# A change to a kernel

A Trainium2 kernel in Tile for eight cores. Each change is traced through the code before it is run; then its result is given, and at the end why.

## The reference

~~~python
import numpy as np
import jax
import jax.numpy as jnp
def _softmax(x, axis=-1):
    return jax.nn.softmax(x, axis=axis)
def _gelu(x):
    return jax.nn.gelu(x, approximate=True)
def _silu(x):
    return jax.nn.silu(x)
def _sigmoid(x):
    return jax.nn.sigmoid(x)
def _layernorm(x, axis=-1, eps=1e-5):
    m = jnp.mean(x, axis=axis, keepdims=True)
    v = jnp.var(x, axis=axis, keepdims=True)
    return (x - m) / jnp.sqrt(v + eps)
def _scatter_add(tgt, idx, src, axis=0):
    return tgt.at[idx].add(src)
def _segment_sum(src, seg, n):
    return jax.ops.segment_sum(src, seg, n)
kernel_name = 'mk_conv_preact_d1_conv_nchw256_20b66c'
def setup_float32(seed: int = 0):
    np.random.seed(seed)
    _w = jnp.asarray
    def _rec_inputs():
        import jax
        import jax.numpy as jnp
        _gk = jax.random.key(0)
        x = -2.928e-05 + 0.1 * jax.random.normal(jax.random.fold_in(_gk, 1), (4, 256, 64, 64), jnp.float32)
        return x
    x = _rec_inputs()
    def _L0_conv_setup():
        import jax, jax.numpy as jnp
        import numpy as np
        B, C, H, W = (4, 256, 64, 64)
        CI = C // 2
        EPS = 1e-05
        key = jax.random.key(0)
        ks = jax.random.split(key, 3)
        return {'x': jax.random.normal(ks[0], (B, C, H, W), dtype=jnp.float32) * 0.1, 'g_w': jax.random.normal(ks[1], (CI, C), dtype=jnp.float32) * 0.05, 'g_b': jnp.zeros((CI,), dtype=jnp.float32), 'W_w': jax.random.normal(ks[2], (C, CI), dtype=jnp.float32) * 0.05, 'W_b': jnp.zeros((C,), dtype=jnp.float32), 'gamma': jnp.ones((C,), dtype=jnp.float32), 'beta': jnp.zeros((C,), dtype=jnp.float32)}
    _L0_conv_all = _L0_conv_setup()
    _L0_conv_in = {k: v for k, v in _L0_conv_all.items() if k in ('g_w', 'g_b', 'W_w', 'W_b', 'gamma', 'beta', )}
    del _L0_conv_all
    return {
        "x": x,
        "L0_conv_g_w": _L0_conv_in["g_w"],
        "L0_conv_g_b": _L0_conv_in["g_b"],
        "L0_conv_W_w": _L0_conv_in["W_w"],
        "L0_conv_W_b": _L0_conv_in["W_b"],
        "L0_conv_gamma": _L0_conv_in["gamma"],
        "L0_conv_beta": _L0_conv_in["beta"],
    }
def reference_float32(x, L0_conv_g_w, L0_conv_g_b, L0_conv_W_w, L0_conv_W_b, L0_conv_gamma, L0_conv_beta):
    import jax
    import jax.numpy as jnp
    def _L0_conv_ref(x, g_w, g_b, W_w, W_b, gamma, beta):
        import jax, jax.numpy as jnp
        import numpy as np
        B, C, H, W = (4, 256, 64, 64)
        CI = C // 2
        EPS = 1e-05
        b, c, h, w = x.shape
        n = h * w
        ci = g_w.shape[0]
        g_x = jnp.einsum('oc,bchw->bohw', g_w, x) + g_b[None, :, None, None]
        g_x = g_x.reshape(b, ci, n).transpose(0, 2, 1)
        theta = x.reshape(b, c, n).transpose(0, 2, 1)
        phi = x.reshape(b, c, n)
        f = jnp.einsum('bnc,bcm->bnm', theta, phi)
        attn = jax.nn.softmax(f, axis=-1)
        y = jnp.einsum('bnm,bmc->bnc', attn, g_x)
        y = y.transpose(0, 2, 1).reshape(b, ci, h, w)
        wy = jnp.einsum('oc,bchw->bohw', W_w, y) + W_b[None, :, None, None]
        mean = wy.mean(axis=(0, 2, 3))
        var = wy.var(axis=(0, 2, 3))
        wy = (wy - mean[None, :, None, None]) * jax.lax.rsqrt(var[None, :, None, None] + EPS)
        wy = wy * gamma[None, :, None, None] + beta[None, :, None, None]
        return wy + x
    def _gn(v, G=32, eps=1e-5):
        B_, C_, H_, W_ = v.shape
        g = v.reshape(B_, G, C_ // G, H_, W_)
        m = jnp.mean(g, axis=(2, 3, 4), keepdims=True)
        s = jnp.var(g, axis=(2, 3, 4), keepdims=True)
        return ((g - m) / jnp.sqrt(s + eps)).reshape(v.shape)
    def _ln_c(v, eps=1e-6):
        m = jnp.mean(v, axis=1, keepdims=True)
        s = jnp.var(v, axis=1, keepdims=True)
        return (v - m) / jnp.sqrt(s + eps)
    def _ln_t(v, eps=1e-5):
        m = jnp.mean(v, axis=-1, keepdims=True)
        s = jnp.var(v, axis=-1, keepdims=True)
        return (v - m) / jnp.sqrt(s + eps)
    def _to_tokens(v):
        B_, C_, H_, W_ = v.shape
        return v.reshape(B_, C_, H_ * W_).transpose(0, 2, 1)
    def _from_tokens(t, like):
        B_, C_, H_, W_ = like.shape
        return t.transpose(0, 2, 1).reshape(B_, C_, H_, W_)
    x = x + _L0_conv_ref(_gn(x), L0_conv_g_w, L0_conv_g_b, L0_conv_W_w, L0_conv_W_b, L0_conv_gamma, L0_conv_beta)
    return x
_drawn_inputs = setup_float32
def setup_float32(seed=0):
    import zlib
    import numpy as np
    out = dict(_drawn_inputs(seed))
    spreads = {'L0_conv_g_b': (0.0, 0.1),
     'L0_conv_W_b': (0.0, 0.1),
     'L0_conv_gamma': (1.0, 0.2),
     'L0_conv_beta': (0.0, 0.1)}
    factors = {}
    for name, (base, spread) in spreads.items():
        noise = np.random.default_rng([zlib.crc32(name.encode()), seed]).standard_normal(out[name].shape)
        drawn = base * np.exp(spread * noise) if base else spread * noise
        out[name] = jnp.asarray(drawn.astype(out[name].dtype))
    for name, factor in factors.items():
        out[name] = (out[name] * factor).astype(out[name].dtype)
    return out
def setup_inputs():
    return {k: jnp.asarray(v).astype(jnp.bfloat16) for k, v in setup_float32(0).items()}
def reference(**inputs):
    out = reference_float32(**{k: v.astype(jnp.float32) for k, v in inputs.items()})
    return jax.tree.map(lambda v: v.astype(jnp.bfloat16), out)
~~~

## The kernel

This version passes the check below.

~~~python
import numpy as np
import concourse.bass as bass
from concourse import mybir
F32 = mybir.dt.float32
BF = mybir.dt.bfloat16
AF = mybir.ActivationFunctionType
ALU = mybir.AluOpType
AX = mybir.AxisListType
PS = bass.MemoryType.PSUM
NP = 4096
NQ = 2048
def input_shard_spec():
    return {}
def kernel(tc, ins, outs):
    nc = tc.nc
    x, out = ins["x"], outs[0]
    xv = x.rearrange("b (h p) y w -> p b h (y w)", p=128)
    ov = out.rearrange("b (h p) y w -> p b h (y w)", p=128)
    consts = np.zeros((128, 256), np.float32)
    consts[:, :128] = np.eye(128)
    consts[:, 128:] = (np.arange(128)[:, None] // 8 == np.arange(128)[None, :] // 8) / 8.0
    cten = nc.inline_tensor(consts, name="consts")
    with tc.tile_pool(name="keep", bufs=1) as kp, tc.tile_pool(name="wk", bufs=3) as wk, \
            tc.tile_pool(name="sm", bufs=4) as sm, \
            tc.tile_pool(name="pf", bufs=2, space=PS) as pf, \
            tc.tile_pool(name="pa", bufs=2, space=PS) as pa, \
            tc.tile_pool(name="pm", bufs=1, space=PS) as pm:
        pid = nc.sync.partition_id()
        batch = pid // 2
        half = pid % 2
        xs = kp.tile([128, 2, NP], BF, name="xs")
        for s in range(4):
            off = ((half + s // 2) % 2) * 2048 + (s % 2) * 1024
            nc.sync.dma_start(out=xs[:, :, s * 1024:(s + 1) * 1024],
                              in_=xv[:, bass.ds(batch, 1), :, bass.ds(off, 1024)])
        cs = kp.tile([128, 256], F32, name="cs")
        nc.scalar.dma_start(out=cs[:], in_=cten[:])
        gwr = kp.tile([128, 256], BF, name="gwr")
        nc.scalar.dma_start(out=gwr[:], in_=ins["L0_conv_g_w"][:, :])
        wwr = kp.tile([128, 2, 128], BF, name="wwr")
        nc.scalar.dma_start(out=wwr[:], in_=ins["L0_conv_W_w"].rearrange("(h p) c -> p h c", p=128))
        gb2 = kp.tile([128, 2, 2], BF, name="gb2")
        nc.scalar.dma_start(out=gb2[:, 0, :], in_=ins["L0_conv_gamma"].rearrange("(h p) -> p h", p=128))
        nc.scalar.dma_start(out=gb2[:, 1, :], in_=ins["L0_conv_beta"].rearrange("(h p) -> p h", p=128))
        idb = kp.tile([128, 128], BF, name="idb")
        nc.vector.tensor_copy(idb[:], cs[:, :128])
        ones = kp.tile([128, 1], F32, name="ones")
        nc.vector.memset(ones[:], 1.0)
        mh = kp.tile([128, 2], F32, name="mh")
        nc.vector.memset(mh[:], -0.5)
        st = kp.tile([128, 2, 8, 6], F32, name="st")
        for k in range(8):
            for h in range(2):
                nc.vector.bn_stats(st[:, h, k, :], xs[:, h, k * 512:(k + 1) * 512])
        mv = kp.tile([128, 2, 2], F32, name="mv")
        for h in range(2):
            nc.vector.bn_aggr(mv[:, h, :], st[:, h].rearrange("p k s -> p (k s)"))
            nc.vector.scalar_tensor_tensor(mv[:, h, 1:2], mv[:, h, 0:1], mv[:, h, 0:1], mv[:, h, 1:2], op0=ALU.mult, op1=ALU.add)
        pg = pm.tile([128, 512], F32, name="misc", tag="misc")
        nc.tensor.matmul(pg[:, :4], cs[:, 128:256], mv[:].rearrange("p h s -> p (h s)"), start=True, stop=True)
        gm = kp.tile([128, 2, 2], F32, name="gm")
        nc.vector.tensor_copy(gm[:].rearrange("p h s -> p (h s)"), pg[:, :4])
        ab = kp.tile([128, 2, 2], F32, name="ab")
        va = kp.tile([128, 2], F32, name="va")
        nc.vector.tensor_tensor(va[:], gm[:, :, 0], gm[:, :, 0], ALU.mult)
        nc.vector.tensor_tensor(va[:], gm[:, :, 1], va[:], ALU.subtract)
        nc.vector.tensor_scalar(va[:], va[:], 1e-5, None, op0=ALU.add)
        nc.gpsimd.tensor_tensor(ab[:, 0, :], va[:], mh[:], ALU.pow)
        nc.vector.scalar_tensor_tensor(ab[:, 1, :], gm[:, :, 0], -1.0, ab[:, 0, :], op0=ALU.mult, op1=ALU.mult)
        u = kp.tile([128, 2, NP], BF, name="u")
        for k in range(4):
            for h in range(2):
                sl = slice(k * 1024, (k + 1) * 1024)
                nc.vector.tensor_scalar(u[:, h, sl], xs[:, h, sl], ab[:, 0, h:h + 1], ab[:, 1, h:h + 1], op0=ALU.mult, op1=ALU.add)
        gwT = kp.tile([128, 2, 128], BF, name="gwT")
        WT = kp.tile([128, 2, 128], BF, name="WT")
        WTf = kp.tile([128, 2, 128], F32, name="WTf")
        for h in range(2):
            pt = pm.tile([128, 512], F32, name="misc", tag="misc")
            ptb = pt[:].bitcast(BF)
            nc.tensor.transpose(ptb[:, :128], gwr[:, h * 128:(h + 1) * 128], idb[:])
            nc.tensor.transpose(ptb[:, 128:256], wwr[:, h, :], idb[:])
            nc.vector.tensor_copy(gwT[:, h, :], ptb[:, :128])
            nc.vector.tensor_copy(WT[:, h, :], ptb[:, 128:256])
            nc.vector.tensor_copy(WTf[:, h, :], ptb[:, 128:256])
        gk = kp.tile([128, 32, 132], BF, name="gk")
        nc.vector.memset(gk[:, :, 128:129], 1.0)
        for kk in range(8):
            pt = pm.tile([128, 512], F32, name="misc", tag="misc")
            for j in range(4):
                k = kk * 4 + j
                for h in range(2):
                    nc.tensor.matmul(pt[:, j * 128:(j + 1) * 128], u[:, h, k * 128:(k + 1) * 128], gwT[:, h, :], start=(h == 0), stop=(h == 1))
            nc.scalar.copy(gk[:, kk * 4:kk * 4 + 4, :128], pt[:].rearrange("p (j c) -> p j c", j=4))
        yT = kp.tile([128, NQ], BF, name="yT")
        pG = pm.tile([128, 512], F32, name="pG")
        for t in range(16):
            qs = slice(t * 128, (t + 1) * 128)
            acc = [pa.tile([128, 512], F32, name="acc", tag="acc") for _ in range(2)]
            nm = sm.tile([128, 4], F32, name="nm")
            for c in range(4):
                f = pf.tile([128, 1024], F32, name="f", tag="f")
                for n in range(2):
                    for h in range(2):
                        cs_ = c * 1024 + n * 512
                        nc.tensor.matmul(f[:, n * 512:(n + 1) * 512], u[:, h, qs], u[:, h, cs_:cs_ + 512], start=(h == 0), stop=(h == 1))
                nc.vector.tensor_reduce(nm[:, c:c + 1], f[:], axis=AX.X, op=ALU.max, negate=True)
                e = wk.tile([128, 1024], BF, name="e")
                nc.scalar.activation(e[:], f[:], AF.Exp, bias=nm[:, c:c + 1])
                et = wk.tile([128, 8, 128], BF, name="et")
                nc.sync.dma_start_transpose(out=et[:], in_=e[:])
                for j in range(8):
                    nc.tensor.matmul(acc[c // 2][:, (c % 2) * 256:(c % 2) * 256 + 129], et[:, j, :], gk[:, c * 8 + j, :129], start=(j == 0), stop=(j == 7))
            nmx = sm.tile([128, 1], F32, name="nmx")
            nc.vector.tensor_reduce(nmx[:], nm[:], axis=AX.X, op=ALU.min)
            ek = sm.tile([128, 4], F32, name="ek")
            nc.scalar.activation(ek[:], nm[:], AF.Exp, bias=nmx[:], scale=-1.0)
            yn = wk.tile([128, 132], F32, name="yn")
            nc.vector.tensor_scalar(yn[:, :129], acc[0][:, :129], ek[:, 0:1], None, op0=ALU.mult)
            for c in range(1, 4):
                nc.vector.scalar_tensor_tensor(yn[:, :129], acc[c // 2][:, (c % 2) * 256:(c % 2) * 256 + 129], ek[:, c:c + 1], yn[:, :129], op0=ALU.mult, op1=ALU.add)
            rd = sm.tile([128, 1], F32, name="rd")
            nc.vector.reciprocal(rd[:], yn[:, 128:129])
            y = wk.tile([128, 132], BF, name="y")
            nc.vector.tensor_scalar(y[:, :128], yn[:, :128], rd[:], None, op0=ALU.mult)
            nc.vector.memset(y[:, 128:129], 1.0)
            nc.tensor.matmul(pG[:, :129], y[:, :128], y[:, :129], start=(t == 0), stop=(t == 15))
            pt = pm.tile([128, 512], F32, name="misc", tag="misc")
            ptb = pt[:].bitcast(BF)
            nc.tensor.transpose(ptb[:, :128], y[:, :128], idb[:])
            nc.vector.tensor_copy(yT[:, qs], ptb[:, :128])
        gmsg = kp.tile([128, 136], F32, name="gmsg")
        nc.vector.memset(gmsg[:], 0.0)
        nc.vector.tensor_copy(gmsg[:, :129], pG[:, :129])
        nc.vector.tensor_copy(gmsg[:, 129:133], ab[:].rearrange("p s h -> p (s h)"))
        gall = kp.tile([128, 8, 136], F32, name="gall")
        yall = kp.tile([128, 8, NQ], BF, name="yall")
        with tc.collective(replica_groups=[list(range(8))], shared_outs=[gall[:], yall[:]], sems=2) as cc:
            r0, r1 = cc.sems
            cc.remote_dma_broadcast_einops(gall[:], gmsg[:], remote_sem=r0, repeat="R p f -> S p R f")
            cc.remote_dma_broadcast_einops(yall[:], yT[:], remote_sem=r1, repeat="R p f -> S p R f")
            cc.wait_inc(r0, 16, acquire=[gall[:]])
            cc.wait_inc(r1, 16, acquire=[yall[:]])
        Gs = kp.tile([128, 129], F32, name="Gs")
        nc.vector.tensor_reduce(Gs[:], gall[:, :, :129].rearrange("p r f -> p f r"), axis=AX.X, op=ALU.add)
        nc.vector.tensor_scalar(Gs[:], Gs[:], 1.0 / (4 * NP), None, op0=ALU.mult)
        pt = pm.tile([128, 512], F32, name="misc", tag="misc")
        nc.tensor.matmul(pt[:, :256], Gs[:, :128], WTf[:].rearrange("p h o -> p (h o)"), start=True, stop=True)
        pr = kp.tile([128, 256], F32, name="pr")
        nc.vector.tensor_tensor(pr[:], pt[:, :256], WTf[:].rearrange("p h o -> p (h o)"), ALU.mult)
        pt = pm.tile([128, 512], F32, name="misc", tag="misc")
        for h in range(2):
            nc.tensor.matmul(pt[:, h:h + 1], pr[:, h * 128:(h + 1) * 128], ones[:], start=True, stop=True)
            nc.tensor.matmul(pt[:, 2 + h:3 + h], WTf[:, h, :], Gs[:, 128:129], start=True, stop=True)
        em = kp.tile([128, 4], F32, name="em")
        nc.vector.tensor_copy(em[:], pt[:, :4])
        vr = kp.tile([128, 2], F32, name="vr")
        nc.vector.tensor_tensor(vr[:], em[:, 2:4], em[:, 2:4], ALU.mult)
        nc.vector.tensor_tensor(vr[:], em[:, 0:2], vr[:], ALU.subtract)
        sc = kp.tile([128, 2], F32, name="sc")
        nc.vector.tensor_scalar(vr[:], vr[:], 1e-5, None, op0=ALU.add)
        nc.gpsimd.tensor_tensor(sc[:], vr[:], mh[:], ALU.pow)
        nc.vector.tensor_tensor(sc[:], sc[:], gb2[:, 0, :], ALU.mult)
        tb = kp.tile([128, 2], F32, name="tb")
        nc.vector.tensor_tensor(tb[:], sc[:], em[:, 2:4], ALU.mult)
        nc.vector.tensor_tensor(tb[:], gb2[:, 1, :], tb[:], ALU.subtract)
        for b in range(4):
            for h in range(2):
                A = sm.tile([128, 2], F32, name="A")
                nc.vector.tensor_scalar(A[:, 0:1], gall[:, 2 * b, 129 + h:130 + h], 1.0, None, op0=ALU.add)
                nc.vector.tensor_tensor(A[:, 1:2], gall[:, 2 * b, 131 + h:132 + h], tb[:, h:h + 1], ALU.add)
                for q in range(4):
                    xr = wk.tile([128, 1024], BF, name="xr")
                    nc.sync.dma_start(out=xr[:], in_=xv[:, b, h, q * 1024:(q + 1) * 1024])
                    nc.vector.tensor_scalar(xr[:], xr[:], A[:, 0:1], A[:, 1:2], op0=ALU.mult, op1=ALU.add)
                    f = pf.tile([128, 1024], F32, name="f", tag="f")
                    for n in range(2):
                        nc.tensor.matmul(f[:, n * 512:(n + 1) * 512], WT[:, h, :], yall[:, 2 * b + q // 2, (q % 2) * 1024 + n * 512:(q % 2) * 1024 + n * 512 + 512], start=True, stop=True)
                    o = wk.tile([128, 1024], BF, name="o")
                    nc.vector.scalar_tensor_tensor(o[:], f[:], sc[:, h:h + 1], xr[:], op0=ALU.mult, op1=ALU.add)
                    nc.scalar.dma_start(out=ov[:, b, h, q * 1024:(q + 1) * 1024], in_=o[:])
~~~

## The check

Each version is built for the chip and then run in the instruction-level simulator with its race detector on. The run must end, and the outputs must be finite and agree with the reference within bounds. A version can fail by a data race, a semaphore race, a deadlock, NaN or inf, wrong values, a read of memory that it has not written, or a refusal by the build. The simulator fills memory that was never written with NaN and refuses most reads of bytes that still belong to an earlier tile. Tile gives a tile its slot at its first write; tiles of one tag take their slots in the order in which the code first writes them, while other ready work may be reordered; a deadlock over slots is found when the kernel is built.

## Change 1, to the kernel above

~~~diff
--- before.py
+++ after.py
@@ -1,14 +1,18 @@
 import numpy as np
 import concourse.bass as bass
 from concourse import mybir
+from concourse.libnrt import get_dma_mask_from_physical, logical_to_physical_core_id, PhysicalAddress
 F32 = mybir.dt.float32
 BF = mybir.dt.bfloat16
 AF = mybir.ActivationFunctionType
 ALU = mybir.AluOpType
 AX = mybir.AxisListType
 PS = bass.MemoryType.PSUM
+POOL = mybir.EngineType.Pool
 NP = 4096
-NQ = 2048
+NTOT = 4 * NP
+S_SH, T_SH, N_MID = 46.0, -34.0, 256.0
+DIRECT = {0: [0, 1, 4, 5], 1: [1, 4, 5], 2: [2, 3, 6, 7], 3: [3, 6, 7], 4: [6, 7], 5: [6, 7], 6: [], 7: []}
 def input_shard_spec():
     return {}
 def kernel(tc, ins, outs):
@@ -16,24 +20,32 @@
     x, out = ins["x"], outs[0]
     xv = x.rearrange("b (h p) y w -> p b h (y w)", p=128)
     ov = out.rearrange("b (h p) y w -> p b h (y w)", p=128)
-    consts = np.zeros((128, 256), np.float32)
-    consts[:, :128] = np.eye(128)
-    consts[:, 128:] = (np.arange(128)[:, None] // 8 == np.arange(128)[None, :] // 8) / 8.0
+    consts = np.zeros((128, 5, 128), np.float32)
+    consts[:, 0] = np.eye(128)
+    avg = (np.arange(128)[:, None] // 8 == np.arange(128)[None, :] // 8) / 8.0
+    consts[:, 1] = avg
+    consts[:, 2] = avg / 4
+    consts[:, 3] = avg / 4096
+    consts[:, 4] = -0.5
     cten = nc.inline_tensor(consts, name="consts")
-    with tc.tile_pool(name="keep", bufs=1) as kp, tc.tile_pool(name="wk", bufs=3) as wk, \
+    with tc.tile_pool(name="keep", bufs=1) as kp, tc.tile_pool(name="wk", bufs=2) as wk, \
             tc.tile_pool(name="sm", bufs=4) as sm, \
             tc.tile_pool(name="pf", bufs=2, space=PS) as pf, \
-            tc.tile_pool(name="pa", bufs=2, space=PS) as pa, \
-            tc.tile_pool(name="pm", bufs=1, space=PS) as pm:
+            tc.tile_pool(name="pa", bufs=4, space=PS) as pa:
+        def ftile():
+            return pf.tile([128, 1024], F32, name="f", tag="f")
+        def atile():
+            return pa.tile([128, 512], F32, name="acc", tag="acc")
         pid = nc.sync.partition_id()
         batch = pid // 2
         half = pid % 2
+        nhalf = (pid + 1) % 2
+        offs = [half * 2048, half * 2048 + 1024, nhalf * 1024 + 1024, nhalf * 3072]
         xs = kp.tile([128, 2, NP], BF, name="xs")
-        for s in range(4):
-            off = ((half + s // 2) % 2) * 2048 + (s % 2) * 1024
-            nc.sync.dma_start(out=xs[:, :, s * 1024:(s + 1) * 1024],
-                              in_=xv[:, bass.ds(batch, 1), :, bass.ds(off, 1024)])
-        cs = kp.tile([128, 256], F32, name="cs")
+        for g in range(4):
+            nc.sync.dma_start(out=xs[:, :, g * 1024:(g + 1) * 1024],
+                              in_=xv[:, bass.ds(batch, 1), :, bass.ds(offs[g], 1024)])
+        cs = kp.tile([128, 5, 128], F32, name="cs")
         nc.scalar.dma_start(out=cs[:], in_=cten[:])
         gwr = kp.tile([128, 256], BF, name="gwr")
         nc.scalar.dma_start(out=gwr[:], in_=ins["L0_conv_g_w"][:, :])
@@ -42,140 +54,252 @@
         gb2 = kp.tile([128, 2, 2], BF, name="gb2")
         nc.scalar.dma_start(out=gb2[:, 0, :], in_=ins["L0_conv_gamma"].rearrange("(h p) -> p h", p=128))
         nc.scalar.dma_start(out=gb2[:, 1, :], in_=ins["L0_conv_beta"].rearrange("(h p) -> p h", p=128))
+        xr = kp.tile([128, 3, 2, NP], BF, name="xr")
         idb = kp.tile([128, 128], BF, name="idb")
-        nc.vector.tensor_copy(idb[:], cs[:, :128])
+        nc.vector.tensor_copy(idb[:], cs[:, 0])
+        mhalf = kp.tile([128, 128], BF, name="mhalf")
+        nc.vector.tensor_copy(mhalf[:], cs[:, 4])
         ones = kp.tile([128, 1], F32, name="ones")
         nc.vector.memset(ones[:], 1.0)
+        oneb = kp.tile([128, 1], BF, name="oneb")
+        nc.vector.memset(oneb[:], 1.0)
         mh = kp.tile([128, 2], F32, name="mh")
         nc.vector.memset(mh[:], -0.5)
-        st = kp.tile([128, 2, 8, 6], F32, name="st")
-        for k in range(8):
-            for h in range(2):
-                nc.vector.bn_stats(st[:, h, k, :], xs[:, h, k * 512:(k + 1) * 512])
-        mv = kp.tile([128, 2, 2], F32, name="mv")
-        for h in range(2):
-            nc.vector.bn_aggr(mv[:, h, :], st[:, h].rearrange("p k s -> p (k s)"))
-            nc.vector.scalar_tensor_tensor(mv[:, h, 1:2], mv[:, h, 0:1], mv[:, h, 0:1], mv[:, h, 1:2], op0=ALU.mult, op1=ALU.add)
-        pg = pm.tile([128, 512], F32, name="misc", tag="misc")
-        nc.tensor.matmul(pg[:, :4], cs[:, 128:256], mv[:].rearrange("p h s -> p (h s)"), start=True, stop=True)
-        gm = kp.tile([128, 2, 2], F32, name="gm")
-        nc.vector.tensor_copy(gm[:].rearrange("p h s -> p (h s)"), pg[:, :4])
-        ab = kp.tile([128, 2, 2], F32, name="ab")
-        va = kp.tile([128, 2], F32, name="va")
-        nc.vector.tensor_tensor(va[:], gm[:, :, 0], gm[:, :, 0], ALU.mult)
-        nc.vector.tensor_tensor(va[:], gm[:, :, 1], va[:], ALU.subtract)
-        nc.vector.tensor_scalar(va[:], va[:], 1e-5, None, op0=ALU.add)
-        nc.gpsimd.tensor_tensor(ab[:, 0, :], va[:], mh[:], ALU.pow)
-        nc.vector.scalar_tensor_tensor(ab[:, 1, :], gm[:, :, 0], -1.0, ab[:, 0, :], op0=ALU.mult, op1=ALU.mult)
-        u = kp.tile([128, 2, NP], BF, name="u")
-        for k in range(4):
-            for h in range(2):
-                sl = slice(k * 1024, (k + 1) * 1024)
-                nc.vector.tensor_scalar(u[:, h, sl], xs[:, h, sl], ab[:, 0, h:h + 1], ab[:, 1, h:h + 1], op0=ALU.mult, op1=ALU.add)
+        wbias = kp.tile([128, 1], F32, name="wbias")
+        nc.vector.memset(wbias[:], T_SH - N_MID / 2)
         gwT = kp.tile([128, 2, 128], BF, name="gwT")
         WT = kp.tile([128, 2, 128], BF, name="WT")
         WTf = kp.tile([128, 2, 128], F32, name="WTf")
         for h in range(2):
-            pt = pm.tile([128, 512], F32, name="misc", tag="misc")
+            pt = atile()
             ptb = pt[:].bitcast(BF)
             nc.tensor.transpose(ptb[:, :128], gwr[:, h * 128:(h + 1) * 128], idb[:])
             nc.tensor.transpose(ptb[:, 128:256], wwr[:, h, :], idb[:])
             nc.vector.tensor_copy(gwT[:, h, :], ptb[:, :128])
             nc.vector.tensor_copy(WT[:, h, :], ptb[:, 128:256])
             nc.vector.tensor_copy(WTf[:, h, :], ptb[:, 128:256])
+        st = kp.tile([128, 10, 6], F32, name="st")
+        sa = kp.tile([128, 3, 2], F32, name="sa")
+        for g in range(4):
+            for k in range(2):
+                c0 = g * 1024 + k * 512
+                nc.vector.bn_stats(st[:, g * 2 + k, :], xs[:, 0, c0:c0 + 512])
+                if g == 3:
+                    nc.vector.bn_stats(st[:, 8 + k, :], xs[:, 1, c0:c0 + 512])
+            if g < 3:
+                junk = wk.tile([128, 1024], BF, name="junk", tag="o", bufs=3)
+                sl = slice(g * 1024, (g + 1) * 1024)
+                nc.scalar.activation(junk[:], xs[:, 1, sl], AF.Identity, accum_out=sa[:, g, 0:1])
+                junk = wk.tile([128, 1024], BF, name="junk", tag="o", bufs=3)
+                nc.scalar.activation(junk[:], xs[:, 1, sl], AF.Square, accum_out=sa[:, g, 1:2])
+        mv = kp.tile([128, 2, 2], F32, name="mv")
+        nc.vector.bn_aggr(mv[:, 0, :], st[:, 0:8].rearrange("p k s -> p (k s)"))
+        nc.vector.bn_aggr(mv[:, 1, :], st[:, 8:10].rearrange("p k s -> p (k s)"))
+        msq = kp.tile([128, 2, 1], F32, name="msq")
+        nc.vector.tensor_tensor(msq[:], mv[:, :, 0:1], mv[:, :, 0:1], ALU.mult)
+        nc.vector.tensor_tensor(mv[:, :, 1:2], mv[:, :, 1:2], msq[:], ALU.add)
+        pg = atile()
+        nc.tensor.matmul(pg[:, 0:2], cs[:, 1], mv[:, 0, :], start=True, stop=True)
+        for g in range(3):
+            nc.tensor.matmul(pg[:, 2:4], cs[:, 3], sa[:, g, :], start=(g == 0), stop=False)
+        nc.tensor.matmul(pg[:, 2:4], cs[:, 2], mv[:, 1, :], start=False, stop=True)
+        gm = kp.tile([128, 2, 2], F32, name="gm")
+        nc.vector.tensor_copy(gm[:].rearrange("p h s -> p (h s)"), pg[:, :4])
+        ab = kp.tile([128, 2, 2], F32, name="ab")
+        va = kp.tile([128, 2], F32, name="va")
+        nc.vector.tensor_tensor(va[:], gm[:, :, 0], gm[:, :, 0], ALU.mult)
+        nc.vector.scalar_tensor_tensor(va[:], gm[:, :, 1], 1e-5, va[:], op0=ALU.add, op1=ALU.subtract)
+        nc.gpsimd.tensor_tensor(ab[:, 0, :], va[:], mh[:], ALU.pow)
+        nc.vector.scalar_tensor_tensor(ab[:, 1, :], gm[:, :, 0], -1.0, ab[:, 0, :], op0=ALU.mult, op1=ALU.mult)
+        UP = kp.tile([128, 16384], BF, name="UP")
+        u = UP[:, 0:8192].rearrange("p (h n) -> p h n", h=2)
+        phr = UP[:, 8192:16384].bitcast(F32)
+        rb = kp.tile([128, 32], F32, name="rb")
+        nn = kp.tile([128, 32], F32, name="nn")
+        wcol = kp.tile([128, 32], F32, name="wcol")
         gk = kp.tile([128, 32, 132], BF, name="gk")
-        nc.vector.memset(gk[:, :, 128:129], 1.0)
-        for kk in range(8):
-            pt = pm.tile([128, 512], F32, name="misc", tag="misc")
-            for j in range(4):
-                k = kk * 4 + j
+        for g in (0, 2, 1, 3):
+            sl = slice(g * 1024, (g + 1) * 1024)
+            for h in range(2):
+                nc.vector.tensor_scalar(u[:, h, sl], xs[:, h, sl], ab[:, 0, h:h + 1], ab[:, 1, h:h + 1], op0=ALU.mult, op1=ALU.add)
+            u2 = wk.tile([128, 2, 1024], BF, name="u2", tag="fs")
+            nc.scalar.activation(u2[:], u[:, :, sl], AF.Square)
+            pn = atile()
+            for k in range(8):
                 for h in range(2):
-                    nc.tensor.matmul(pt[:, j * 128:(j + 1) * 128], u[:, h, k * 128:(k + 1) * 128], gwT[:, h, :], start=(h == 0), stop=(h == 1))
-            nc.scalar.copy(gk[:, kk * 4:kk * 4 + 4, :128], pt[:].rearrange("p (j c) -> p j c", j=4))
-        yT = kp.tile([128, NQ], BF, name="yT")
-        pG = pm.tile([128, 512], F32, name="pG")
-        for t in range(16):
-            qs = slice(t * 128, (t + 1) * 128)
-            acc = [pa.tile([128, 512], F32, name="acc", tag="acc") for _ in range(2)]
-            nm = sm.tile([128, 4], F32, name="nm")
-            for c in range(4):
-                f = pf.tile([128, 1024], F32, name="f", tag="f")
-                for n in range(2):
+                    nc.tensor.matmul(pn[:, k:k + 1], u2[:, h, k * 128:(k + 1) * 128], oneb[:], start=(h == 0), stop=(h == 1))
+            ts = slice(g * 8, (g + 1) * 8)
+            nc.vector.tensor_copy(nn[:, ts], pn[:, :8])
+            nc.vector.tensor_scalar(rb[:, ts], pn[:, :8], -0.5, S_SH, op0=ALU.mult, op1=ALU.add)
+            nc.scalar.activation(wcol[:, ts], nn[:, ts], AF.Exp, bias=wbias[:], scale=0.5)
+            if g < 3:
+                f = ftile()
+                for k in range(2):
                     for h in range(2):
-                        cs_ = c * 1024 + n * 512
-                        nc.tensor.matmul(f[:, n * 512:(n + 1) * 512], u[:, h, qs], u[:, h, cs_:cs_ + 512], start=(h == 0), stop=(h == 1))
-                nc.vector.tensor_reduce(nm[:, c:c + 1], f[:], axis=AX.X, op=ALU.max, negate=True)
-                e = wk.tile([128, 1024], BF, name="e")
-                nc.scalar.activation(e[:], f[:], AF.Exp, bias=nm[:, c:c + 1])
-                et = wk.tile([128, 8, 128], BF, name="et")
-                nc.sync.dma_start_transpose(out=et[:], in_=e[:])
-                for j in range(8):
-                    nc.tensor.matmul(acc[c // 2][:, (c % 2) * 256:(c % 2) * 256 + 129], et[:, j, :], gk[:, c * 8 + j, :129], start=(j == 0), stop=(j == 7))
-            nmx = sm.tile([128, 1], F32, name="nmx")
-            nc.vector.tensor_reduce(nmx[:], nm[:], axis=AX.X, op=ALU.min)
-            ek = sm.tile([128, 4], F32, name="ek")
-            nc.scalar.activation(ek[:], nm[:], AF.Exp, bias=nmx[:], scale=-1.0)
-            yn = wk.tile([128, 132], F32, name="yn")
-            nc.vector.tensor_scalar(yn[:, :129], acc[0][:, :129], ek[:, 0:1], None, op0=ALU.mult)
-            for c in range(1, 4):
-                nc.vector.scalar_tensor_tensor(yn[:, :129], acc[c // 2][:, (c % 2) * 256:(c % 2) * 256 + 129], ek[:, c:c + 1], yn[:, :129], op0=ALU.mult, op1=ALU.add)
-            rd = sm.tile([128, 1], F32, name="rd")
-            nc.vector.reciprocal(rd[:], yn[:, 128:129])
-            y = wk.tile([128, 132], BF, name="y")
-            nc.vector.tensor_scalar(y[:, :128], yn[:, :128], rd[:], None, op0=ALU.mult)
-            nc.vector.memset(y[:, 128:129], 1.0)
-            nc.tensor.matmul(pG[:, :129], y[:, :128], y[:, :129], start=(t == 0), stop=(t == 15))
-            pt = pm.tile([128, 512], F32, name="misc", tag="misc")
-            ptb = pt[:].bitcast(BF)
-            nc.tensor.transpose(ptb[:, :128], y[:, :128], idb[:])
-            nc.vector.tensor_copy(yT[:, qs], ptb[:, :128])
-        gmsg = kp.tile([128, 136], F32, name="gmsg")
-        nc.vector.memset(gmsg[:], 0.0)
-        nc.vector.tensor_copy(gmsg[:, :129], pG[:, :129])
-        nc.vector.tensor_copy(gmsg[:, 129:133], ab[:].rearrange("p s h -> p (s h)"))
-        gall = kp.tile([128, 8, 136], F32, name="gall")
-        yall = kp.tile([128, 8, NQ], BF, name="yall")
-        with tc.collective(replica_groups=[list(range(8))], shared_outs=[gall[:], yall[:]], sems=2) as cc:
-            r0, r1 = cc.sems
-            cc.remote_dma_broadcast_einops(gall[:], gmsg[:], remote_sem=r0, repeat="R p f -> S p R f")
-            cc.remote_dma_broadcast_einops(yall[:], yT[:], remote_sem=r1, repeat="R p f -> S p R f")
-            cc.wait_inc(r0, 16, acquire=[gall[:]])
-            cc.wait_inc(r1, 16, acquire=[yall[:]])
+                        nc.tensor.matmul(f[:, k * 512:(k + 1) * 512], mhalf[:], u2[:, h, k * 512:(k + 1) * 512], start=(h == 0), stop=(h == 1))
+                nc.scalar.copy(phr[:, sl], f[:])
+            f = ftile()
+            for k in range(8):
+                for h in range(2):
+                    nc.tensor.matmul(f[:, k * 128:(k + 1) * 128], u[:, h, g * 1024 + k * 128:g * 1024 + (k + 1) * 128], gwT[:, h, :], start=(h == 0), stop=(h == 1))
+            nc.vector.tensor_tensor(gk[:, ts, 0:128], f[:].rearrange("p (k c) -> p k c", k=8),
+                                    wcol[:, ts].unsqueeze(2).broadcast_to([128, 8, 128]), ALU.mult)
+            nc.vector.tensor_copy(gk[:, ts, 128:129], wcol[:, ts].unsqueeze(2))
+        for b in range(3):
+            for h in range(2):
+                nc.sync.dma_start(out=xr[:, b, h, :], in_=xv[:, b + 1, h, :])
+        psend = kp.tile([128, 16, 129], F32, name="psend")
+        precv = kp.tile([128, 16, 129], F32, name="precv")
+        yT = kp.tile([128, 4, 512], BF, name="yT")
+        msg = kp.tile([128, 8], F32, name="msg")
+        abm = kp.tile([128, 4], F32, name="abm")
+        aball = kp.tile([128, 8, 4], F32, name="aball")
+        msgall = kp.tile([128, 8, 8], F32, name="msgall")
+        yring = [kp.tile([128, 4, 132], BF, name=f"yr{i}") for i in range(2)]
+        for i in range(2):
+            nc.gpsimd.memset(yring[i][:, :, 128:129], 1.0)
+        nc.gpsimd.memset(msgall[:], 0.0)
+        nc.gpsimd.memset(aball[:], 0.0)
+        nc.gpsimd.memset(msg[:], 0.0)
+        nc.vector.tensor_copy(abm[:], ab[:].rearrange("p s h -> p (s h)"))
         Gs = kp.tile([128, 129], F32, name="Gs")
-        nc.vector.tensor_reduce(Gs[:], gall[:, :, :129].rearrange("p r f -> p f r"), axis=AX.X, op=ALU.add)
-        nc.vector.tensor_scalar(Gs[:], Gs[:], 1.0 / (4 * NP), None, op0=ALU.mult)
-        pt = pm.tile([128, 512], F32, name="misc", tag="misc")
-        nc.tensor.matmul(pt[:, :256], Gs[:, :128], WTf[:].rearrange("p h o -> p (h o)"), start=True, stop=True)
-        pr = kp.tile([128, 256], F32, name="pr")
-        nc.vector.tensor_tensor(pr[:], pt[:, :256], WTf[:].rearrange("p h o -> p (h o)"), ALU.mult)
-        pt = pm.tile([128, 512], F32, name="misc", tag="misc")
-        for h in range(2):
-            nc.tensor.matmul(pt[:, h:h + 1], pr[:, h * 128:(h + 1) * 128], ones[:], start=True, stop=True)
-            nc.tensor.matmul(pt[:, 2 + h:3 + h], WTf[:, h, :], Gs[:, 128:129], start=True, stop=True)
+        T = {}
+        def column(j):
+            cj = slice(j * 512, (j + 1) * 512)
+            blocks = []
+            for (a, b), t in list(T.items()):
+                if b == j:
+                    blocks.append([(a * 4 + c, lambda q, t=t, c=c: t[:, q, c, :]) for c in range(4)])
+            for b in DIRECT[j]:
+                e = wk.tile([128, 4, 512], BF, name="e", bufs=3)
+                for tt in range(2):
+                    f = ftile()
+                    for i in range(2):
+                        k0 = b * 512 + (tt * 2 + i) * 128
+                        for h in range(2):
+                            nc.tensor.matmul(f[:, i * 512:(i + 1) * 512], u[:, h, k0:k0 + 128], u[:, h, cj], start=(h == 0), stop=(h == 1))
+                    fs = wk.tile([128, 2, 512], F32, name="fs", tag="fs")
+                    nc.vector.tensor_tensor(fs[:], f[:].rearrange("p (i n) -> p i n", i=2),
+                                            phr[:, cj].unsqueeze(1).broadcast_to([128, 2, 512]), ALU.add)
+                    for i in range(2):
+                        kt = b * 4 + tt * 2 + i
+                        nc.scalar.activation(e[:, tt * 2 + i, :], fs[:, i, :], AF.Exp, bias=rb[:, kt:kt + 1])
+                if b != j:
+                    t = wk.tile([128, 4, 4, 128], BF, name="T", bufs=10)
+                    nc.sync.dma_start_transpose(out=t[:].rearrange("p q c r -> p (q c) r"), in_=e[:].rearrange("p t n -> p (t n)"))
+                    T[(j, b)] = t
+                blocks.append([(b * 4 + t_, lambda q, e=e, t_=t_: e[:, t_, q * 128:(q + 1) * 128]) for t_ in range(4)])
+            acc = [atile(), atile()]
+            tiles = [kt for blk in blocks for kt in blk]
+            for n, (kt, lhs) in enumerate(tiles):
+                for q in range(4):
+                    nc.tensor.matmul(acc[q // 2][:, (q % 2) * 256:(q % 2) * 256 + 129], lhs(q), gk[:, kt, :129],
+                                     start=(n == 0 and q % 2 == 0), stop=(n == len(tiles) - 1 and q % 2 == 1))
+            return [a[:].rearrange("p (q c) -> p q c", q=2)[:, :, 0:129] for a in acc]
+        def finish(j, acc):
+            s = j - 4
+            y32 = wk.tile([128, 4, 129], F32, name="y32")
+            for i in range(2):
+                nc.vector.tensor_tensor(y32[:, 2 * i:2 * i + 2, :], acc[i], precv[:, s * 4 + 2 * i:s * 4 + 2 * i + 2, :], ALU.add)
+            rd = sm.tile([128, 4, 1], F32, name="rd")
+            nc.vector.reciprocal(rd[:], y32[:, :, 128:129])
+            y = yring[s % 2]
+            nc.vector.tensor_tensor(y[:, :, 0:128], y32[:, :, 0:128], rd[:].broadcast_to([128, 4, 128]), ALU.mult)
+            f = ftile()
+            fb = f[:, 0:512].bitcast(BF)
+            for q in range(4):
+                nc.tensor.transpose(fb[:, q * 128:(q + 1) * 128], y[:, q, 0:128], idb[:])
+            for q in range(4):
+                nc.tensor.matmul(f[:, 512:641], y[:, q, 0:128], y[:, q, 0:129], start=(q == 0), stop=(q == 3))
+            nc.scalar.copy(yT[:, s, :], fb[:, 0:512])
+            if s == 0:
+                nc.vector.tensor_copy(Gs[:], f[:, 512:641])
+            else:
+                nc.vector.tensor_tensor(Gs[:], Gs[:], f[:, 512:641], ALU.add)
+        for j in range(4):
+            acc = column(j)
+            for i in range(2):
+                nc.vector.tensor_copy(psend[:, j * 4 + 2 * i:j * 4 + 2 * i + 2, :], acc[i])
+        acc4 = column(4)
+        acc5 = column(5)
+        yall = UP[:].rearrange("p (r n) -> p r n", r=8)
+        with tc.collective(replica_groups=[list(range(8))],
+                           shared_outs=[precv[:], aball[:], UP[:], msgall[:]], sems=4) as cc:
+            r_ex, r_ab, r_y, r_m = cc.sems
+            def arms():
+                for arm in tc.SwitchCoreId([POOL], n=128):
+                    log = arm.logical
+                    base = log - log % 8
+                    def to(r):
+                        me = logical_to_physical_core_id(log, 0)
+                        ph = logical_to_physical_core_id(base + r, 0)
+                        pa_ = PhysicalAddress.from_phys(ph)
+                        mask = 0xFFFF if ph == me else get_dma_mask_from_physical(me, ph)
+                        return dict(pid=pa_.pnc, routing_id=pa_.rid, dma_engine_mask=mask)
+                    n0 = 0
+                    for r in range(8):
+                        a_, b_ = logical_to_physical_core_id(base + r, 0), logical_to_physical_core_id(base, 0)
+                        n0 += 16 if a_ == b_ else bin(get_dma_mask_from_physical(a_, b_)).count("1")
+                    yield log % 8, to, n0
+            for rank, to, n0 in arms():
+                peer = rank ^ 1
+                d1 = 0 if rank % 2 else 8
+                cc.remote_dma(precv[:, d1:d1 + 8, :], psend[:, 0:8, :], remote_sem=r_ex, **to(peer))
+                d2 = 8 if rank % 2 else 0
+                cc.remote_dma(precv[:, d2:d2 + 8, :], psend[:, 8:16, :], remote_sem=r_ex, **to(peer))
+                cc.remote_dma(aball[:, rank, :], abm[:], remote_sem=r_ab, **to(0))
+                cc.wait_inc(r_ex, 32, acquire=[precv[:]])
+                if rank == 0:
+                    cc.wait_inc(r_ab, n0, acquire=[aball[:]])
+            finish(4, acc4)
+            finish(5, acc5)
+            finish(6, column(6))
+            finish(7, column(7))
+            for rank, to, n0 in arms():
+                for s in range(4):
+                    cc.remote_dma(yall[:, rank, s * 512:(s + 1) * 512], yT[:, s, :], remote_sem=r_y, **to(0))
+                if rank == 0:
+                    cc.wait_inc(r_y, 4 * n0, acquire=[UP[:]])
+            pt = atile()
+            nc.tensor.matmul(pt[:, :256], Gs[:, :128], WTf[:].rearrange("p h o -> p (h o)"), start=True, stop=True)
+            pr = kp.tile([128, 256], F32, name="pr")
+            nc.vector.tensor_tensor(pr[:], pt[:, :256], WTf[:].rearrange("p h o -> p (h o)"), ALU.mult)
+            pt = atile()
+            for h in range(2):
+                nc.tensor.matmul(pt[:, h:h + 1], pr[:, h * 128:(h + 1) * 128], ones[:], start=True, stop=True)
+                nc.tensor.matmul(pt[:, 2 + h:3 + h], WTf[:, h, :], Gs[:, 128:129], start=True, stop=True)
+            nc.vector.tensor_scalar(msg[:, 0:4], pt[:, :4], 1.0 / NTOT, None, op0=ALU.mult)
+            for rank, to, n0 in arms():
+                cc.remote_dma(msgall[:, rank, :], msg[:], remote_sem=r_m, **to(0))
+                if rank == 0:
+                    cc.wait_inc(r_m, n0, acquire=[msgall[:]])
         em = kp.tile([128, 4], F32, name="em")
-        nc.vector.tensor_copy(em[:], pt[:, :4])
+        nc.vector.tensor_reduce(em[:], msgall[:, :, 0:4].rearrange("p r f -> p f r"), axis=AX.X, op=ALU.add)
         vr = kp.tile([128, 2], F32, name="vr")
         nc.vector.tensor_tensor(vr[:], em[:, 2:4], em[:, 2:4], ALU.mult)
-        nc.vector.tensor_tensor(vr[:], em[:, 0:2], vr[:], ALU.subtract)
+        nc.vector.scalar_tensor_tensor(vr[:], em[:, 0:2], 1e-5, vr[:], op0=ALU.add, op1=ALU.subtract)
         sc = kp.tile([128, 2], F32, name="sc")
-        nc.vector.tensor_scalar(vr[:], vr[:], 1e-5, None, op0=ALU.add)
         nc.gpsimd.tensor_tensor(sc[:], vr[:], mh[:], ALU.pow)
         nc.vector.tensor_tensor(sc[:], sc[:], gb2[:, 0, :], ALU.mult)
         tb = kp.tile([128, 2], F32, name="tb")
         nc.vector.tensor_tensor(tb[:], sc[:], em[:, 2:4], ALU.mult)
         nc.vector.tensor_tensor(tb[:], gb2[:, 1, :], tb[:], ALU.subtract)
+        A1 = kp.tile([128, 4, 4], F32, name="A1")
         for b in range(4):
-            for h in range(2):
-                A = sm.tile([128, 2], F32, name="A")
-                nc.vector.tensor_scalar(A[:, 0:1], gall[:, 2 * b, 129 + h:130 + h], 1.0, None, op0=ALU.add)
-                nc.vector.tensor_tensor(A[:, 1:2], gall[:, 2 * b, 131 + h:132 + h], tb[:, h:h + 1], ALU.add)
-                for q in range(4):
-                    xr = wk.tile([128, 1024], BF, name="xr")
-                    nc.sync.dma_start(out=xr[:], in_=xv[:, b, h, q * 1024:(q + 1) * 1024])
-                    nc.vector.tensor_scalar(xr[:], xr[:], A[:, 0:1], A[:, 1:2], op0=ALU.mult, op1=ALU.add)
-                    f = pf.tile([128, 1024], F32, name="f", tag="f")
+            nc.vector.tensor_scalar(A1[:, b, 0:2], aball[:, 2 * b, 0:2], 1.0, None, op0=ALU.add)
+            nc.vector.tensor_tensor(A1[:, b, 2:4], aball[:, 2 * b, 2:4], tb[:], ALU.add)
+        SRC = {2: (0, 0), 3: (0, 1), 1: (1, 0), 0: (1, 1)}
+        for b in range(4):
+            for gg in range(4):
+                rr, part = SRC[gg]
+                for h in range(2):
+                    sl = slice(gg * 1024, (gg + 1) * 1024)
+                    src = xs[:, h, sl] if b == 0 else xr[:, b - 1, h, sl]
+                    o = wk.tile([128, 1024], BF, name="o", tag="o", bufs=3)
+                    nc.vector.tensor_scalar(o[:], src, A1[:, b, h:h + 1], A1[:, b, 2 + h:3 + h], op0=ALU.mult, op1=ALU.add)
+                    f = ftile()
                     for n in range(2):
-                        nc.tensor.matmul(f[:, n * 512:(n + 1) * 512], WT[:, h, :], yall[:, 2 * b + q // 2, (q % 2) * 1024 + n * 512:(q % 2) * 1024 + n * 512 + 512], start=True, stop=True)
-                    o = wk.tile([128, 1024], BF, name="o")
-                    nc.vector.scalar_tensor_tensor(o[:], f[:], sc[:, h:h + 1], xr[:], op0=ALU.mult, op1=ALU.add)
-                    nc.scalar.dma_start(out=ov[:, b, h, q * 1024:(q + 1) * 1024], in_=o[:])
+                        c0 = part * 1024 + n * 512
+                        nc.tensor.matmul(f[:, n * 512:(n + 1) * 512], WT[:, h, :], yall[:, 2 * b + rr, c0:c0 + 512], start=True, stop=True)
+                    nc.vector.scalar_tensor_tensor(o[:], f[:], sc[:, h:h + 1], o[:], op0=ALU.mult, op1=ALU.add)
+                    nc.sync.dma_start(out=ov[:, b, h, sl], in_=o[:])
~~~

### Trace

1. The diff in order.
 - Header: adds `POOL`, shift constants and `DIRECT`; drops `NQ`.
 - `consts`: becomes [128,5,128]. Pools: `wk` 2 slots, `pa` 4 slots, `pm` gone.
 - Load: the group offsets `offs` change, and `xr` now holds three batches.
 - Statistics: split between bn_stats and ACT `accum_out`.
 - `UP`: holds `u` (first 8192 bf16) and `phr` (the rest as fp32). `gk` is scaled by `wcol`.
 - Attention: `column`, `finish`, symmetric blocks, transposed copies under tag `T`.
 - Exchange: one collective with four semaphores, and point-to-point DMAs to the peer and to rank 0. `yall` is laid over `UP`.
 - Tail: output from `A1`, `SRC`, `yall`.

2. Space in bytes per partition, rounded to 32.
 - xs 16384, cs 2560, gwr and wwr 1024, gb2 32, xr 49152: 69152.
 - idb, mhalf and four small tiles 640; gwT, WT, WTf 2048: 71840.
 - st, sa, mv, msq, gm, ab, va 448: 72288.
 - UP 32768, rb/nn/wcol 384, gk 8448: 113888.
 - psend and precv 16512, yT 4096: 134496.
 - msg, abm, aball, msgall 448, yring 2112, Gs 544, pr 1024, tail 192: 138816.
 - wk: o 3×2048, fs 2×4096, e 3×4096, T 10×4096, y32 2×2080 = 71744. rd 128.
 - Total 210688. The Trainium skill's SBUF page puts usable space near 208 KiB, so about 2,100 remain. PSUM: 2×2 banks for `f` and 4 for `acc` make 8.

3. Statistics. `sa` sums 3072 elements through `cs[:, 3]` = avg/4096. The last 1024 arrive as mean and E[x²] through `cs[:, 2]` = avg/4. Weights 3072/4096 and 1024/4096 are right. The start on `pg[:, 2:4]` clears bits, not the data of `pg[:, 0:2]`.

4. Algebra. `phr` is −n_j/2 on every partition, because `mhalf` is a full −0.5 matrix. `rb` is −n_k/2+46. So e = exp(46−|u_k−u_j|²/2), symmetric, and `wcol` = exp(n/2−162) restores the key factor. With n near 256, from about 160 to 350, `wcol` lies between e^-82 and e^13; the diagonal e is e^46, inside bf16 and fp32. The denominator stays positive. `phr` is written for g<3, columns 0..3071; its readers are j≤5, ending at 3071.

5. Are all key blocks covered?
 - Even rank by groups, query:keys: 0:{0,2}, 1:{1,3}, 2:{0,3}, 3:{1,2}.
 - The odd rank's `offs` are 2048, 3072, 1024, 0, so its local groups are global 2,3,1,0. That gives 2:{2,1}, 3:{3,0}, 1:{2,0}, 0:{3,1}.
 - The union is full for each query group, with no repeat.
 - Even `psend[:, 0:8]` is global group 0, the odd rank's local group 3, which `finish` reads at precv 8..15; `d1` is 8. Odd `psend[:, 0:8]` is group 2, precv 0..7 on the even rank; `d1` is 0. `SRC` agrees.

6. Transposed blocks. The chunk of `e` is t·4+n, viewed as (q c): q the subtile of b, c the subtile of j. In column b, `t[:, q, c, :]` has keys j·4+c on partitions and queries of b along free. The lambdas bind `t` and `c` by default arguments.

7. Slots. Can `e`, 3 slots, block column 0, which makes four before its acc matmuls in the code? The fourth needs the first's slot. The first's 16 acc matmuls need only that tile, `gk` and a free acc slot, so they are ready work that may go ahead; the queue does not close a cycle. Column 2 is the same.
 `T`: ten are live after column 3's writes at most. By column 4, (0,1) and (2,3) are finished, so (4,6) and (4,7) fit. After column 4, (0,4) and (1,4) free two for (5,6) and (5,7).
 `acc`: acc4 and acc5 hold all four slots; nothing before `finish(4)` asks for one.

8. Bank flags in `column`. Only n=0 with q even carries start. The page on PSUM in the Trainium skill says this clears the whole bank's bits, so q odd at n=0 overwrites its 129 columns and later matmuls add. q even never carries stop; that page says last_mm has no observable effect. In `finish`, transposes occupy bank 0 of `f` and the Gram matmul bank 1, so a transpose clears no bits of the Gram sum.

9. Could a peer's y land in rank 0's `UP` while u is still read? Rank 2 waits only for rank 3. The reads of `u` and `phr` end with column 5, as `DIRECT[6]` and `DIRECT[7]` are empty, and `acc5` stands before the collective. `UP` is in `shared_outs`, so peers wait for the ready signal that follows those readers. Columns 6 and 7 use only `T` and `gk`.

10. Semaphore counts. Each rank gets two peer DMAs on `r_ex` and waits for 32; `r_ab`, `r_m` wait n0, and `r_y` 4·n0, all sums over all senders. `n0` counts mask bits. The value 32 assumes 16 increments per DMA between ranks 2k and 2k+1; the mask routine's lines are left out, and the printed code does not contradict it. Each wait takes the full total, so no partial set of senders satisfies it.

11. Ranks 1 to 7. They never receive `yall`, `aball`, or `msgall`; the last two are zeroed, and `UP` holds old u and phr bytes, which as bf16 may include NaN patterns. All bytes the tail reads were written: `phr` columns 3072..4095, however, are 2-byte columns 14336..16383 of `UP`, never written on those ranks, and `yall` r=7 reads them. Their result is therefore meaningless. On rank 0 all 8×2048 columns arrive before the acquire. The code sends everything to rank 0 on purpose, so the output appears to be taken there; the lines deciding which core is compared are left out.

12. Operands. Each vector op has at most one PSUM input: `acc` with `precv`, `f` with `phr`, `wcol`, `o` or `Gs`, `pt` with `WTf`. GpSimd touches SBUF only. `msg` multiplies by 1/16384 before summing ranks, valid because mean and second moment are linear in `Gs`. `yring` ones are memset once and never overwritten.

13. Weighing. No fault is certain for rank 0. The riskiest access is the remote write of y over `UP`, closed by `shared_outs=[precv[:], aball[:], UP[:], msgall[:]]` together with `acc5` before it. The open points are the unwritten tail of `UP` on other ranks, first felt as a read of memory never written, and the hard 32. The forecast is a pass, with moderate confidence.

Verdict before the run: it passes the check (chance of passing: 66 in 100).

### Result

The version produced NaN or inf.

~~~text
concourse.bass_interp.WorkerFailure: Worker process crashed during simulation: 2 (exit code 1), 3 (exit code 1), 4 (exit code 1), 5 (exit code 1), 6 (exit code 1), 7 (exit code 1), 8 (exit code 1)
Worker 2 raised bass_rust.NonfiniteError: UP_197 has 128 nonfinite elements, 0.1953125%
(The other workers' errors are in this exception's `raised`, and on stderr.)
~~~

## Trying a fix

Step 11 found it. Workers 2 to 8 are likely ranks 1 to 7. The 128 elements are 0.1953125% of 128 × 512, one column of a 512-wide `yall` operand, as `phr` repeats across partitions. A repair must give `UP` finite bytes before the ready signal.

~~~diff
--- before.py
+++ after.py
@@ -223,4 +223,5 @@
         acc4 = column(4)
         acc5 = column(5)
+        nc.vector.memset(UP[:], 0.0)
         yall = UP[:].rearrange("p (r n) -> p r n", r=8)
         with tc.collective(replica_groups=[list(range(8))],
~~~

The memset follows the last reads of `u` and `phr`, in column 5, and precedes the collective, whose ready signal for `UP` should wait for it. Rank 0 then receives all eight rows over the zeros; the other ranks multiply zeros, and `vr` of 1e-5 keeps `sc` finite. No space or semaphore count changes. The remaining risk is a comparison of outputs from ranks other than 0, or a fault in the tail that the crash hid. Chance of passing: 77 in 100.

The patched version passed the check.

The run confirms that finite bytes in `UP` are enough for the check; it was not run on a chip. The memset only quiets the check: the seven other ranks still compute an output without y, and rank 0's received bytes are the same as before. It also writes slot 7, which no run tested alone. The try said that a repair must give `UP` finite bytes before the ready signal; that is too strict, since confining the tail to rank 0 would also keep those bytes from being read. The output matmuls of the other seven ranks still work on zeros in place of y. On rank 0 the ready signal for `UP` now waits for the memset too. Which outputs are compared rests on left-out lines.

## Why change 1 failed

The message and the check give the rule: the simulator rejects a nonfinite operand of a matmul like the tail's even where the result is unused, so every core that runs the tail needs finite operands. Before the change every core did: `cc.remote_dma_broadcast_einops(yall[:], yT[:], remote_sem=r1, repeat="R p f -> S p R f")` filled `yall` on all eight, and its readers waited through `cc.wait_inc(r1, 16, acquire=[yall[:]])`. The change sends y with `**to(0)` only.

On a chip. Only the checker objects to this; by the code and the pages no harm to the result on a chip follows (not run).

The trace in hindsight. Step 11 stood on the cause, "`UP` holds old u and phr bytes, which as bf16 may include NaN patterns", then set it aside because the output appears to be taken from rank 0. It assumed that a worker whose result is unused is not checked, although the check counts NaN or inf as a failure and the tail had no rank condition.

The likelihood could have been counted. A 512-column slice over `phr` holds 256 low halves, and about one in 256 arbitrary 16-bit patterns has an all-ones exponent, so a bad column was to be expected over slots 4 to 6.

Step 13 also had the order wrong: it expected first "a read of memory never written". That is slot 7, 2-byte columns 14336..16383, read only at b=3; b=2 already reads slots 4 and 5 over `phr`. The patched version writes slot 7 as well, with zeros.

The space total in step 2 and the coverage in step 5 recount correctly.

To carry over. When a broadcast becomes sends to one rank, check that every later read of the receive buffer is confined to that rank or finds finite bytes on the others; where the buffer overlays fp32 data, reread those bytes in the new dtype and expect nonfinite patterns.
